# A change to a kernel

A Trainium2 kernel in Tile for eight cores. Each change is traced through the code before it is run; then its result is given, and at the end why.

## The inputs

From the reference program:

~~~python
kernel_name = 'mk_decoder_postln_d1_seqx_r8_0d24fe'
~~~

The reference program's inputs, by name, type and shape, before any split over the cores:

~~~text
x: bfloat16 [16, 100, 128]
ctx_1024: bfloat16 [16, 1444, 128]
L0_attn_Wh: bfloat16 [128, 128]
L0_attn_bh: bfloat16 [128]
L0_attn_Wq: bfloat16 [128, 128]
L0_attn_bq: bfloat16 [128]
L0_attn_Wk: bfloat16 [128, 128]
L0_attn_bk: bfloat16 [128]
L0_attn_Wv: bfloat16 [128, 128]
L0_attn_bv: bfloat16 [128]
L0_attn_beta: bfloat16 [128]
L0_attn_ln_w: bfloat16 [128]
L0_attn_ln_b: bfloat16 [128]
L0_attn_Wo: bfloat16 [128, 128]
L0_attn_bo: bfloat16 [128]
L0_xattn_qln_g: bfloat16 [128]
L0_xattn_qln_b: bfloat16 [128]
L0_xattn_kvln_g: bfloat16 [128]
L0_xattn_kvln_b: bfloat16 [128]
L0_xattn_Wq: bfloat16 [128, 128]
L0_xattn_Wk: bfloat16 [128, 128]
L0_xattn_Wv: bfloat16 [128, 128]
L0_xattn_Wg: bfloat16 [128, 128]
L0_xattn_bg: bfloat16 [128]
L0_xattn_Wo: bfloat16 [128, 128]
L0_ffn_Wr: bfloat16 [128, 8]
L0_ffn_Wg: bfloat16 [8, 128, 512]
L0_ffn_Wu: bfloat16 [8, 128, 512]
L0_ffn_Wd: bfloat16 [8, 512, 128]
~~~

## The kernel

This version passes the check below.

~~~python
import math
import numpy as np
import ml_dtypes
import concourse.tile as tile
from concourse import bass, mybir
N_CORES = 8
NB = 2
NQ = 100
C = 128
NH = 16
KEYS = 1444
NT = 11
REM = KEYS - NT * 128
NE = 8
HID = 512
EPS = 1e-5
HALF = 8 * NQ
DEPTH_SCALE = 1.0 / math.sqrt(12)
F32 = mybir.dt.float32
BF16 = mybir.dt.bfloat16
ALU = mybir.AluOpType
ACT = mybir.ActivationFunctionType
C_ID = 0
C_M144 = 128
C_HM = C_M144 + 144
C_END = C_HM + 4
def _consts():
    a = np.zeros((128, C_END), np.float32)
    a[:, C_ID:C_ID + 128] = np.eye(128)
    j = np.arange(128)
    a[:, C_M144:C_M144 + 128] = (j[:, None] % NH) == (j[None, :] % NH)
    a[:, C_M144 + 128:C_M144 + 144] = (j[:, None] % NH) == np.arange(NH)[None, :]
    for i in range(4):
        a[:, C_HM + i] = ((j % 32) // 8) == i
    return a.astype(ml_dtypes.bfloat16)
def input_shard_spec():
    ax = ("core_a", "core_b", "hbm")
    return {"x": (ax, None, None), "ctx_1024": (ax, None, None)}
def kernel(tc, ins, outs):
    nc = tc.nc
    x, ctx, out = ins["x"], ins["ctx_1024"], outs[0]
    V, S, G, T = nc.vector, nc.scalar, nc.gpsimd, nc.tensor
    consts_d = nc.inline_tensor(_consts())
    from contextlib import ExitStack
    with ExitStack() as es:
        cp = es.enter_context(tc.sbuf_pool(name="cp", bufs=1))
        wk = es.enter_context(tc.sbuf_pool(name="wk", bufs=2))
        pp = es.enter_context(tc.sbuf_pool(name="pp", bufs=4))
        ps = es.enter_context(tc.psum_pool(name="ps", bufs=2))
        def row(name):
            return ins[name][:].unsqueeze(0)
        def col(name):
            return ins[name][:].unsqueeze(1)
        xs = cp.tile([NQ, NB, C], BF16, name="xs")
        nc.sync.dma_start(out=xs[:], in_=x[:, :, :].rearrange("b n c -> n b c"))
        cst = cp.tile([128, C_END], BF16, name="cst")
        S.dma_start(out=cst[:], in_=consts_d[:])
        ident = cst[:, C_ID:C_ID + 128]
        m144 = cst[:, C_M144:C_M144 + 144]
        hmask = cst[:, C_HM:C_HM + 4]
        brow = cp.tile([1, 7, 128], BF16, name="brow")
        BK, BQ, BV, BH, BETA, BO, BG = range(7)
        for i, nm in ((BK, "attn_bk"), (BV, "attn_bv"), (BQ, "attn_bq"), (BH, "attn_bh"), (BETA, "attn_beta")):
            G.dma_start(out=brow[:, i, :], in_=row("L0_" + nm))
        wkvh = cp.tile([128, 3, 128], BF16, name="wkvh")
        wq = cp.tile([128, 128], BF16, name="wq")
        xw = cp.tile([128, 5, 128], BF16, name="xw")
        XQ, XK, XV, XG, XO = range(5)
        cx = cp.tile([128, 23, C], BF16, name="cx")
        wo = cp.tile([128, 128], BF16, name="wo")
        lnw_b = cp.tile([NQ, 128], BF16, name="lnw_b")
        lnb_b = cp.tile([NQ, 128], BF16, name="lnb_b")
        lncol = cp.tile([128, 4], BF16, name="lncol")
        def load_ctx(b, t0, n, eng):
            s0 = 12 * b + t0
            eng.dma_start(out=cx[:, s0:s0 + n, :],
                          in_=ctx[b, 128 * t0:128 * (t0 + n), :].rearrange("(p t) d -> p t d", t=n))
        V.memset(cx[:, 11, :], 0.0)
        nc.sync.dma_start(out=wkvh[:, 0, :], in_=ins["L0_attn_Wk"][:, :])
        nc.sync.dma_start(out=wq[:], in_=ins["L0_attn_Wq"][:, :])
        nc.sync.dma_start(out=wkvh[:, 1, :], in_=ins["L0_attn_Wv"][:, :])
        load_ctx(0, 0, 4, nc.sync)
        nc.sync.dma_start(out=wkvh[:, 2, :], in_=ins["L0_attn_Wh"][:, :])
        nc.sync.dma_start(out=xw[:, XK, :], in_=ins["L0_xattn_Wk"][:, :])
        nc.sync.dma_start(out=xw[:, XQ, :], in_=ins["L0_xattn_Wq"][:, :])
        nc.sync.dma_start(out=lnw_b[:], in_=ins["L0_attn_ln_w"][:].partition_broadcast(NQ))
        nc.sync.dma_start(out=lnb_b[:], in_=ins["L0_attn_ln_b"][:].partition_broadcast(NQ))
        nc.sync.dma_start(out=xw[:, XV, :], in_=ins["L0_xattn_Wv"][:, :])
        for i, nm in enumerate(["kvln_g", "kvln_b", "qln_g", "qln_b"]):
            G.dma_start(out=lncol[:, i:i + 1], in_=col("L0_xattn_" + nm))
        G.dma_start(out=brow[:, BO, :], in_=row("L0_attn_bo"))
        G.dma_start(out=brow[:, BG, :], in_=row("L0_xattn_bg"))
        nc.sync.dma_start(out=wo[:], in_=ins["L0_attn_Wo"][:, :])
        load_ctx(0, 4, 7, nc.sync)
        nc.sync.dma_start(out=xw[:, XG, :], in_=ins["L0_xattn_Wg"][:, :])
        nc.sync.dma_start(out=xw[:, XO, :], in_=ins["L0_xattn_Wo"][:, :])
        nc.sync.dma_start(out=cx[0:REM, 11, :], in_=ctx[0, 128 * NT:KEYS, :])
        nc.sync.dma_start(out=cx[64:64 + REM, 11, :], in_=ctx[1, 128 * NT:KEYS, :])
        load_ctx(1, 0, 11, nc.sync)
        wr = cp.tile([128, NE], BF16, name="wr")
        nc.sync.dma_start(out=wr[:], in_=ins["L0_ffn_Wr"][:, :])
        wg = cp.tile([128, NE, HID], BF16, name="wg")
        wu = cp.tile([128, NE, HID], BF16, name="wu")
        wd = cp.tile([128, NE, HID], BF16, name="wd")
        for h in range(2):
            e = slice(4 * h, 4 * h + 4)
            nc.sync.dma_start(out=wg[:, e, :], in_=ins["L0_ffn_Wg"][e].rearrange("e c h -> c e h"))
            nc.sync.dma_start(out=wu[:, e, :], in_=ins["L0_ffn_Wu"][e].rearrange("e c h -> c e h"))
            nc.sync.dma_start(out=wd[:, e, :].rearrange("p e (t c) -> p e t c", t=4),
                              in_=ins["L0_ffn_Wd"][e].rearrange("e (p t) c -> p e t c", t=4))
        ones = cp.tile([1, 2 * NQ], BF16, name="ones")
        V.memset(ones[:], 1.0)
        vo = cp.tile([NQ, NB, 144], BF16, name="vo")
        V.memset(vo[:, :, 128:144], 1.0)
        tw = cp.tile([1, 4], F32, name="tw")
        S.activation(tw[:, 0:1], ones[:, 0:1], ACT.Sigmoid)
        vext = cp.tile([128, 24, NH, 9], BF16, name="vext")
        V.memset(vext[:, 0:11, :, 8], 1.0)
        V.memset(vext[:, 12:23, :, 8], 1.0)
        for s_, k0 in ((11, 0), (23, 64)):
            G.memset(vext[:, s_, :, :], 0.0)
            G.memset(vext[k0:k0 + REM, s_, :, 8], 1.0)
        xhT = cp.tile([128, 23, 128], BF16, name="xhT")
        neghalf = cp.tile([128, 4], F32, name="neghalf")
        V.memset(neghalf[:], -0.5)
        epsc = cp.tile([128, 2], F32, name="epsc")
        V.memset(epsc[:, 0:1], EPS)
        V.memset(epsc[:, 1:2], EPS * EPS / (1.0 + EPS))
        Pb = [cp.tile([128, HALF + 28], BF16, name="P%d" % i) for i in range(4)]
        for i in range(4):
            G.memset(Pb[i][:, HALF:HALF + 28], 0.0)
        def psm(nm="mm", shape=(128, 512), dt=F32):
            return ps.tile(list(shape), dt, name=nm, tag="mm", bufs=3)
        def pss():
            return ps.tile([128, 2, 512], F32, name="ss", tag="ss")
        def bn(src, nm):
            st = wk.tile([NQ, 6], F32, name="st" + nm)
            mv = wk.tile([NQ, 2], F32, name="mv" + nm)
            V.bn_stats(st[:], src)
            V.bn_aggr(mv[:], st[:])
            return mv
        def rsqrt(dst, var, eps):
            p, n = var.shape[0], var.shape[1]
            ve = wk.tile([128, 4], F32, name="ve")
            G.tensor_scalar_add(ve[0:p, 0:n], var, eps)
            G.tensor_tensor(out=dst, in0=ve[0:p, 0:n], in1=neghalf[0:p, 0:n], op=ALU.pow)
        xT = cp.tile([128, NB, NQ], BF16, name="xT")
        ks = cp.tile([NQ, NB, 128], BF16, name="ks")
        qT = cp.tile([128, NB, NQ], BF16, name="qT")
        hw = cp.tile([NQ, NB, 128], F32, name="hw")
        hb = cp.tile([NQ, NB, 128], F32, name="hb")
        wkm = cp.tile([128, 4, 128], BF16, name="wkm")
        A = cp.tile([128, 4, 512], BF16, name="A")
        wT = cp.tile([128, 3, 128], BF16, name="wT")
        lnf = cp.tile([128, 4], F32, name="lnf")
        Us = [cp.tile([128, NH * NQ], BF16, name="U%d" % b) for b in range(NB)]
        x1s = [cp.tile([NQ, 128], F32, name="x1_%d" % b) for b in range(NB)]
        gates = [cp.tile([NQ, 128], F32, name="gate%d" % b) for b in range(NB)]
        x2s = [cp.tile([NQ, 128], F32, name="x2_%d" % b) for b in range(NB)]
        x2bs = [cp.tile([NQ, 128], BF16, name="x2b_%d" % b) for b in range(NB)]
        x2Ts = [cp.tile([128, NQ], BF16, name="x2T_%d" % b) for b in range(NB)]
        xcs = [cp.tile([128, NE, NQ], BF16, name="xc_%d" % b) for b in range(NB)]
        D = {}
        def phase_a(b):
            xb = xs[:, b, :]
            p2 = psm()
            T.matmul(p2[:, 0:144], lhsT=ks[:, b, :], rhs=vo[:, b, :], start=True, stop=True)
            M = wk.tile([128, 144], BF16, name="M")
            V.tensor_mul(M[:], p2[:, 0:144], m144)
            yield "kv"
            p3 = psm()
            T.matmul(p3[0:NQ, 0:144], lhsT=qT[:, b, :], rhs=M[:], start=True, stop=True)
            yield "num"
            r = wk.tile([NQ, 16], F32, name="rden")
            V.reciprocal(r[:], p3[0:NQ, 128:144])
            at = wk.tile([NQ, 128], F32, name="at")
            V.tensor_mul(at[:].rearrange("p (m h) -> p m h", h=NH),
                         p3[0:NQ, 0:128].rearrange("p (m h) -> p m h", h=NH),
                         r[:].unsqueeze(1).to_broadcast([NQ, 8, NH]))
            mv = bn(at[:], "a")
            rs = wk.tile([NQ, 1], F32, name="rsa")
            rsqrt(rs[:], mv[:, 1:2], EPS)
            yield "stat"
            V.scalar_tensor_tensor(at[:], in0=at[:], scalar=mv[:, 0:1], in1=hw[:, b, :],
                                   op0=ALU.subtract, op1=ALU.mult)
            yield "stt"
            if b:
                yield
            gt = wk.tile([NQ, 128], BF16, name="gt")
            V.scalar_tensor_tensor(gt[:], in0=at[:], scalar=rs[:], in1=hb[:, b, :], op0=ALU.mult, op1=ALU.add)
            yield "gt"
            if b:
                yield
            p4 = psm()
            T.matmul(p4[0:NQ, 0:128], lhsT=ones[:, 0:NQ], rhs=brow[:, BO, :], start=True, stop=False)
            pg = psm("gTp", (128, NQ), BF16)
            T.transpose(pg[:], gt[:], ident[0:NQ, 0:NQ])
            yield "T"
            gT = wk.tile([128, NQ], BF16, name="gT")
            V.tensor_copy(gT[:], pg[:])
            yield "gT"
            if b:
                yield
            T.matmul(p4[0:NQ, 0:128], lhsT=gT[:], rhs=wo[:], start=False, stop=True)
            yield "wo"
            y = wk.tile([NQ, 128], F32, name="ya")
            V.scalar_tensor_tensor(y[:], in0=p4[0:NQ, 0:128], scalar=0.0, in1=xb, op0=ALU.max, op1=ALU.add)
            mv = bn(y[:], "b")
            r2 = wk.tile([NQ, 2], F32, name="r2")
            rsqrt(r2[:, 0:1], mv[:, 1:2], EPS * EPS / (1.0 + EPS))
            rsqrt(r2[:, 1:2], mv[:, 1:2], EPS)
            yield "stat2"
            if b:
                yield
                yield
            z = wk.tile([NQ, 128], BF16, name="z")
            V.tensor_scalar(z[:], y[:], mv[:, 0:1], r2[:, 0:1], op0=ALU.subtract, op1=ALU.mult)
            yield "z"
            if b:
                yield
            pz = psm("zTp", (128, NQ), BF16)
            T.transpose(pz[:], z[:], ident[0:NQ, 0:NQ])
            yield "zT"
            qn = wk.tile([128, NQ], BF16, name="qn")
            V.tensor_scalar(qn[:], pz[:], lnf[:, 2:3], lnf[:, 3:4], op0=ALU.mult, op1=ALU.add)
            D["a", b] = (y, mv, r2, qn)
            yield "qn"
        def make_u(b):
            qn = D["a", b][3]
            U = Us[b]
            if b == 0:
                ups = []
                for gp in range(2):
                    u2 = pss()
                    for g2 in range(2):
                        g = 2 * gp + g2
                        for i in range(4):
                            T.matmul(u2[:, g2, NQ * i:NQ * i + NQ], lhsT=A[:, g, 128 * i:128 * i + 128], rhs=qn[:],
                                     start=True, stop=True)
                    ups.append(u2)
                for gp in range(2):
                    V.tensor_copy(U[:, 800 * gp:800 * gp + 400], ups[gp][:, 0, 0:400])
                    S.copy(out=U[:, 800 * gp + 400:800 * gp + 800], in_=ups[gp][:, 1, 0:400])
                yield
                return
            for g in range(4):
                up = psm()
                for i in range(4):
                    T.matmul(up[:, NQ * i:NQ * i + NQ], lhsT=A[:, g, 128 * i:128 * i + 128], rhs=qn[:],
                             start=True, stop=True)
                V.tensor_copy(U[:, 400 * g:400 * g + 400], up[:, 0:400])
                yield
        def phase_b(b):
            y, mv, r2, qn = D["a", b]
            V.tensor_scalar(x1s[b][:], y[:], mv[:, 0:1], r2[:, 1:2], op0=ALU.subtract, op1=ALU.mult)
            p6 = psm()
            T.matmul(p6[0:NQ, 0:128], lhsT=ones[:, 0:NQ], rhs=brow[:, BG, :], start=True, stop=False)
            T.matmul(p6[0:NQ, 0:128], lhsT=qn[:], rhs=wT[:, 1, :], start=False, stop=True)
            yield
            yield
            S.activation(gates[b][:], p6[0:NQ, 0:128], ACT.Tanh, scale=0.5)
            G.tensor_scalar(gates[b][:], gates[b][:], 1.0, 0.5, op0=ALU.add, op1=ALU.mult)
            yield
        groups = [(0, 4), (4, 4), (8, 4), (12, 4), (16, 4), (20, 3)]
        def pbn(gi, t):
            t0, n = groups[gi]
            if t == 0:
                D["p", gi] = (wk.tile([128, 4, 6], F32, name="cst6"), wk.tile([128, 4, 2], F32, name="cmv", bufs=3),
                              wk.tile([128, 4], F32, name="crs", bufs=3))
            if t < n:
                V.bn_stats(D["p", gi][0][:, t, :], cx[:, t0 + t, :])
        def paggr(gi):
            t0, n = groups[gi]
            st, mv, rs = D["p", gi]
            for t in range(n):
                V.bn_aggr(mv[:, t, :], st[:, t, :])
            rsqrt(rs[:, 0:n], mv[:, 0:n, 1], EPS)
        def pnorm(gi, half):
            t0, n = groups[gi]
            st, mv, rs = D["p", gi]
            if half == 0:
                D["xh", gi] = wk.tile([128, 4, 128], BF16, name="xh")
            xh = D["xh", gi]
            for t in range(2 * half, min(n, 2 * half + 2)):
                V.tensor_scalar(xh[:, t, :], cx[:, t0 + t, :], mv[:, t, 0:1], rs[:, t:t + 1],
                                op0=ALU.subtract, op1=ALU.mult)
        def ptrans(gi):
            t0, n = groups[gi]
            pt = psm("xhTp", (128, 4, 128), BF16)
            for t in range(n):
                T.transpose(pt[:, t, :], D["xh", gi][:, t, :], ident)
            V.tensor_scalar(xhT[:, t0:t0 + n, :], pt[:, 0:n, :], lnf[:, 0:1], lnf[:, 1:2],
                            op0=ALU.mult, op1=ALU.add)
            if gi == 2:
                V.memset(xhT[:, 11, REM:64], 0.0)
                V.memset(xhT[:, 11, 64 + REM:128], 0.0)
        def vproj(gi):
            t0, n = groups[gi]
            pv = psm()
            for t in range(n):
                T.matmul(pv[:, 128 * t:128 * t + 128], lhsT=xhT[:, t0 + t, :], rhs=wT[:, 0, :], start=True, stop=True)
            m = 3 if gi == 2 else n
            V.tensor_copy(vext[:, t0:t0 + m, :, 0:8],
                          pv[:, 0:128 * m].rearrange("p (t h e) -> p t h e", h=NH, e=8))
            if gi == 2:
                for s_, k0 in ((11, 0), (23, 64)):
                    V.tensor_copy(vext[k0:k0 + REM, s_, :, 0:8],
                                  pv[k0:k0 + REM, 384:512].rearrange("p (h e) -> p h e", e=8))
        SC = 1.0 / math.sqrt(8.0)
        def score(k, slot, half, parts):
            P = Pb[k % 4]
            sp = pss()
            for g2 in range(2):
                c0 = HALF * half + 400 * g2
                for (b, k0, kn) in parts:
                    T.matmul(sp[k0:k0 + kn, g2, 0:400], lhsT=xhT[:, slot, k0:k0 + kn],
                             rhs=Us[b][:, c0:c0 + 400], start=True, stop=True, tile_position=(0, k0))
            S.activation(P[:, 0:HALF].rearrange("p (g c) -> p g c", g=2), sp[:, :, 0:400], ACT.Exp, scale=SC)
        def apply(k, slot, half, parts):
            P = Pb[k % 4]
            for (b, k0, kn) in parts:
                vs = 23 if k0 else slot
                for h in range(8):
                    hh = 8 * half + h
                    T.matmul(acc[:, b, 9 * hh:9 * hh + 9], lhsT=P[:, NQ * h:NQ * h + 128],
                             rhs=vext[:, vs, hh, :], start=(k == 0 and h == 0),
                             stop=(slot == (11 if b == 0 else 22)), skip_group_check=True)
        def layernorm(y, dsts):
            mv = bn(y, "c")
            rs = wk.tile([NQ, 1], F32, name="rsc")
            rsqrt(rs[:], mv[:, 1:2], EPS)
            yield 2
            for d in dsts:
                V.tensor_scalar(d, y, mv[:, 0:1], rs[:], op0=ALU.subtract, op1=ALU.mult)
        def post_attn(b):
            t9 = acc[0:NQ, b, :].rearrange("q (h e) -> q h e", e=9)
            r = wk.tile([NQ, NH], F32, name="rx")
            V.reciprocal(r[:], t9[:, :, 8])
            yg = wk.tile([NQ, NH, 8], F32, name="yg")
            V.tensor_mul(yg[:], t9[:, :, 0:8], r[:].unsqueeze(2).to_broadcast([NQ, NH, 8]))
            yb = wk.tile([NQ, 128], BF16, name="yb")
            V.tensor_mul(yb[:], yg[:].rearrange("q h e -> q (h e)"), gates[b][:])
            yield 1
            py = psm("yTp", (128, NQ), BF16)
            T.transpose(py[:], yb[:], ident[0:NQ, 0:NQ])
            yield 0
            yT = wk.tile([128, NQ], BF16, name="yT")
            V.tensor_copy(yT[:], py[:])
            yield 1
            po = psm()
            T.matmul(po[0:NQ, 0:128], lhsT=yT[:], rhs=wT[:, 2, :], start=True, stop=True)
            yield 0
            y = wk.tile([NQ, 128], F32, name="yx")
            V.tensor_add(y[:], po[0:NQ, 0:128], x1s[b][:])
            yield from layernorm(y[:], [x2bs[b][:], x2s[b][:]])
            yield 1
        def route(b):
            px = psm("x2Tp", (128, NQ), BF16)
            T.transpose(px[:], x2bs[b][:], ident[0:NQ, 0:NQ])
            yield 0
            V.tensor_copy(x2Ts[b][:], px[:])
            yield 1
            pr = psm()
            T.matmul(pr[0:NQ, 0:NE], lhsT=x2Ts[b][:], rhs=wr[:], start=True, stop=True)
            yield 0
            mx = wk.tile([NQ, 8], F32, name="mx")
            V.max(mx[:], pr[0:NQ, 0:NE])
            nm = wk.tile([NQ, 1], F32, name="nmx")
            V.tensor_scalar(nm[:], mx[:, 0:1], mx[:, 1:2], -0.5, op0=ALU.add, op1=ALU.mult)
            mk = wk.tile([NQ, NE], F32, name="mk")
            V.tensor_scalar(mk[:], pr[0:NQ, 0:NE], mx[:, 1:2], 0.5 * DEPTH_SCALE, op0=ALU.is_ge, op1=ALU.mult)
            yield 1
            th = wk.tile([NQ, NE], F32, name="th")
            S.activation(th[:], pr[0:NQ, 0:NE], ACT.Tanh, bias=nm[:])
            yield 1
            cw = wk.tile([NQ, NE], BF16, name="cw")
            V.scalar_tensor_tensor(cw[:], in0=th[:], scalar=1.0, in1=mk[:], op0=ALU.add, op1=ALU.mult)
            dg = wk.tile([NQ, NE, NQ], BF16, name="dg")
            for k in range(2):
                V.tensor_mul(dg[:, 4 * k:4 * k + 4, :], ident[0:NQ, 0:NQ].unsqueeze(1).to_broadcast([NQ, 4, NQ]),
                             cw[:, 4 * k:4 * k + 4].unsqueeze(2).to_broadcast([NQ, 4, NQ]))
                yield 1
                pc = psm()
                T.matmul(pc[:, 0:400], lhsT=x2bs[b][:], rhs=dg[:, 4 * k:4 * k + 4, :].rearrange("q e n -> q (e n)"),
                         start=True, stop=True)
                yield 0
                dst = xcs[b][:, 4 * k:4 * k + 4, :].rearrange("c e n -> c (e n)")
                if b == 1:
                    S.copy(out=dst, in_=pc[:, 0:400])
                else:
                    V.tensor_copy(dst, pc[:, 0:400])
                yield 1
        def lagged(g):
            for lag in g:
                for _ in range((lag or 0) + 1):
                    yield
        mine = [cp.tile([NQ, C], BF16, name="mine%d" % b) for b in range(NB)]
        def ffn(b):
            xT2, xc = x2Ts[b], xcs[b]
            po = psm("facc")
            hs = {}
            def gu(e):
                pgu = pss()
                for t in range(4):
                    T.matmul(pgu[:, 0, NQ * t:NQ * t + NQ], lhsT=wg[:, e, t::4], rhs=xT2[:], start=True, stop=True)
                for t in range(4):
                    T.matmul(pgu[:, 1, NQ * t:NQ * t + NQ], lhsT=wu[:, e, t::4], rhs=xc[:, e, :], start=True, stop=True)
                sg = wk.tile([128, 400], BF16, name="sg")
                S.activation(sg[:], pgu[:, 0, 0:400], ACT.Silu)
                hh = wk.tile([128, 400], BF16, name="hh")
                V.tensor_mul(hh[:], sg[:], pgu[:, 1, 0:400])
                hs[e] = hh
            def down(e):
                for t in range(4):
                    T.matmul(po[0:NQ, 0:128], lhsT=hs[e][:, NQ * t:NQ * t + NQ], rhs=wd[:, e, 128 * t:128 * t + 128],
                             start=(e == 0 and t == 0), stop=(e == NE - 1 and t == 3))
            for e in range(NE):
                gu(e)
                yield
                if e:
                    down(e - 1)
            yield
            down(NE - 1)
            y = wk.tile([NQ, 128], F32, name="yf")
            V.tensor_add(y[:], po[0:NQ, 0:128], x2s[b][:])
            yield from layernorm(y[:], [mine[b][:]])
            yield
        def weights_a():
            G.tensor_mul(wkm[:], xw[:, XK, :].unsqueeze(1).to_broadcast([128, 4, 128]),
                         hmask.unsqueeze(2).to_broadcast([128, 4, 128]))
            G.tensor_copy(lnf[:], lncol[:])
            G.tensor_scalar_mul(lnf[:, 2:3], lnf[:, 2:3], (1.0 + EPS) ** -0.5)
        def weights_b():
            pas = []
            for gp in range(2):
                pa = pss()
                for g2 in range(2):
                    g = 2 * gp + g2
                    T.matmul(pa[:, g2, :], lhsT=xw[32 * g:32 * g + 32, XQ, :],
                             rhs=wkm[32 * g:32 * g + 32, :, :].rearrange("p i d -> p (i d)"),
                             start=True, stop=True, tile_position=(32 * g, 0))
                pas.append(pa)
            for gp in range(2):
                S.copy(out=A[:, 2 * gp:2 * gp + 2, :], in_=pas[gp][:])
        def weights_c():
            pt = psm("wTp", (128, 3, 128), BF16)
            for k, i in enumerate((XV, XG, XO)):
                T.transpose(pt[:, k, :], xw[:, i, :], ident)
            S.copy(out=wT[:], in_=pt[:])
        def pull(g, n=1):
            for _ in range(n):
                if next(g, "end") == "end":
                    return
        def chain(*gs):
            for g in gs:
                yield from g
        man = es.enter_context(tc.manual_schedule())
        ptx = psm("xTp", (128, NB, NQ), BF16)
        for b in range(NB):
            T.transpose(ptx[:, b, :], xs[:, b, :], ident[0:NQ, 0:NQ])
        V.tensor_copy(xT[:], ptx[:])
        pkv = [pss() for b in range(NB)]
        def proj(b, i, wi, rows):
            o = pkv[b][0:NQ, 0 if i < 2 else 1, 128 * (i % 2):128 * (i % 2) + 128]
            T.matmul(o, lhsT=xT[:, b, :], rhs=wkvh[:, wi, :], start=True, stop=False)
            for j, rr in enumerate(rows):
                T.matmul(o, lhsT=ones[:, 0:NQ], rhs=brow[:, rr, :], start=False, stop=(j == len(rows) - 1))
            return o
        ko = proj(0, 0, 0, [BK])
        S.activation(ks[:, 0, :], ko, ACT.Sigmoid)
        vp = psm("vp")
        T.matmul(vp[0:NQ, 0:128], lhsT=xT[:, 0, :], rhs=wkvh[:, 1, :], start=True, stop=False)
        T.matmul(vp[0:NQ, 0:128], lhsT=ones[:, 0:NQ], rhs=brow[:, BV, :], start=False, stop=True)
        V.tensor_copy(vo[:, 0, 0:128], vp[0:NQ, 0:128])
        pq = psm("pq")
        T.matmul(pq[:, 0:200], lhsT=wq[:], rhs=xT[:].rearrange("c b q -> c (b q)"), start=True, stop=False)
        T.matmul(pq[:, 0:200], lhsT=brow[:, BQ, :], rhs=ones[:], start=False, stop=True)
        S.activation(qT[:].rearrange("c b q -> c (b q)"), pq[:, 0:200], ACT.Sigmoid)
        a0 = phase_a(0)
        pull(a0)
        k1 = proj(1, 0, 0, [BK])
        S.activation(ks[:, 1, :], k1, ACT.Sigmoid)
        weights_a()
        S.activation(tw[:, 1:2], epsc[0:1, 0:1], ACT.Tanh)
        pbn(0, 0)
        pull(a0)
        h0 = proj(0, 3, 2, [BH, BETA])
        pull(a0)
        v1 = proj(1, 2, 1, [BV])
        S.copy(out=vo[:, 1, 0:128], in_=v1)
        V.tensor_mul(hw[:, 0, :], h0, lnw_b[:])
        pull(a0)
        V.tensor_mul(hb[:, 0, :], h0, lnb_b[:])
        h1 = proj(1, 3, 2, [BH, BETA])
        weights_c()
        pbn(0, 1)
        pull(a0)
        pull(a0)
        pbn(0, 2)
        pbn(0, 3)
        pull(a0)
        pull(a0)
        weights_b()
        paggr(0)
        pull(a0)
        V.tensor_mul(hw[:, 1, :], h1, lnw_b[:])
        V.tensor_mul(hb[:, 1, :], h1, lnb_b[:])
        pbn(1, 0)
        pbn(1, 1)
        pull(a0)
        pull(a0)
        pnorm(0, 0)
        pull(a0)
        pnorm(0, 1)
        for _ in make_u(0):
            pass
        ptrans(0)
        a1 = phase_a(1)
        pull(a1)
        pbn(1, 2)
        pbn(1, 3)
        paggr(1)
        acc = ps.tile([128, 2, 144], F32, name="acc", tag="acc", bufs=1)
        steps = []
        for t in range(NT):
            for half in range(2):
                steps.append((t, half, [(0, 0, 128)]))
        for half in range(2):
            steps.append((11, half, [(0, 0, 64), (1, 64, 64)]))
        for t in range(NT):
            for half in range(2):
                steps.append((12 + t, half, [(1, 0, 128)]))
        streamB = chain(a1, make_u(1))
        b0, b1 = phase_b(0), phase_b(1)
        streamC = lagged(chain(post_attn(0), route(0)))
        for k, st in enumerate(steps):
            score(k, *st)
            if k >= 2:
                apply(k - 2, *steps[k - 2])
            if k == 0:
                vproj(0)
            pull(streamB)
            if 3 <= k < 6:
                pull(b0)
            if 25 <= k < 28:
                pull(b1)
            for g in range(1, 6):
                j = k - 8 * g
                if g > 1 and -14 <= j < -10:
                    pbn(g, j + 14)
                if g > 1 and j == -10:
                    paggr(g)
                if j in (-7, -6):
                    pnorm(g, j + 7)
                if j == -4:
                    ptrans(g)
                if j == -1:
                    vproj(g)
            if k >= 26:
                pull(streamC)
        for k in (44, 45):
            apply(k, *steps[k])
        pull(streamB, 100)
        pull(streamC, 100)
        S.activation(tw[:, 3:4], epsc[0:1, 0:1], ACT.Silu)
        f0 = ffn(0)
        c1 = chain(post_attn(1), route(1))
        pull(c1)
        for _ in range(14):
            pull(f0)
            pull(c1)
        pull(c1, 100)
        pull(f0, 100)
        f1 = ffn(1)
        pull(f1, 100)
        every = [cp.tile([NQ, N_CORES, C], BF16, name="every%d" % b) for b in range(NB)]
        for b in range(NB):
            with tc.collective(replica_groups=[list(range(8))], shared_outs=[every[b][:]], sems=1) as cc:
                (recv,) = cc.sems
                cc.remote_dma_broadcast_einops(every[b][:], mine[b][:], remote_sem=recv, repeat="R p f -> S p R f")
                cc.wait_inc(recv, 16, acquire=[every[b][:]])
            nc.sync.dma_start(out=out[b::2, :, :].rearrange("r n c -> n r c"), in_=every[b][:])
~~~

## The check

Each version is built for the chip and then run in the instruction-level simulator with its race detector on. The run must end, and the outputs must be finite and agree with the reference within bounds. A version can fail by a data race, a semaphore race, a deadlock, NaN or inf, wrong values, a read of memory that it has not written, or a refusal by the build. The simulator fills memory that was never written with NaN and refuses most reads of bytes that still belong to an earlier tile. Tile gives a tile its slot at its first write; tiles of one tag take their slots in the order in which the code first writes them, while other ready work may be reordered; a deadlock over slots is found when the kernel is built.

## Change 1, to the kernel above

~~~diff
--- before.py
+++ after.py
@@ -130,7 +130,9 @@
         for i in range(4):
             G.memset(Pb[i][:, HALF:HALF + 28], 0.0)
         def psm(nm="mm", shape=(128, 512), dt=F32):
-            return ps.tile(list(shape), dt, name=nm, tag="mm", bufs=3)
+            return ps.tile(list(shape), dt, name=nm, tag="mm", bufs=2)
+        def psp(nm="pp", shape=(128, 512), dt=F32):
+            return ps.tile(list(shape), dt, name=nm, tag="pp", bufs=1)
         def pss():
             return ps.tile([128, 2, 512], F32, name="ss", tag="ss")
         def bn(src, nm):
@@ -149,11 +151,12 @@
         qT = cp.tile([128, NB, NQ], BF16, name="qT")
         hw = cp.tile([NQ, NB, 128], F32, name="hw")
         hb = cp.tile([NQ, NB, 128], F32, name="hb")
+        hmf = cp.tile([128, 4], F32, name="hmf")
         wkm = cp.tile([128, 4, 128], BF16, name="wkm")
         A = cp.tile([128, 4, 512], BF16, name="A")
         wT = cp.tile([128, 3, 128], BF16, name="wT")
         lnf = cp.tile([128, 4], F32, name="lnf")
-        Us = [cp.tile([128, NH * NQ], BF16, name="U%d" % b) for b in range(NB)]
+        Us = [[cp.tile([128, 400], BF16, name="U%d%d" % (b, g)) for g in range(4)] for b in range(NB)]
         x1s = [cp.tile([NQ, 128], F32, name="x1_%d" % b) for b in range(NB)]
         gates = [cp.tile([NQ, 128], F32, name="gate%d" % b) for b in range(NB)]
         x2s = [cp.tile([NQ, 128], F32, name="x2_%d" % b) for b in range(NB)]
@@ -185,12 +188,16 @@
                                    op0=ALU.subtract, op1=ALU.mult)
             yield "stt"
             if b:
+                weights_c([1, 2])
                 yield
             gt = wk.tile([NQ, 128], BF16, name="gt")
             V.scalar_tensor_tensor(gt[:], in0=at[:], scalar=rs[:], in1=hb[:, b, :], op0=ALU.mult, op1=ALU.add)
             yield "gt"
             if b:
-                yield
+                pb = phase_b(0)
+                pull(pb)
+                yield
+                pull(pb, 5)
             p4 = psm()
             T.matmul(p4[0:NQ, 0:128], lhsT=ones[:, 0:NQ], rhs=brow[:, BO, :], start=True, stop=False)
             pg = psm("gTp", (128, NQ), BF16)
@@ -227,28 +234,17 @@
             yield "qn"
         def make_u(b):
             qn = D["a", b][3]
-            U = Us[b]
-            if b == 0:
-                ups = []
-                for gp in range(2):
-                    u2 = pss()
-                    for g2 in range(2):
-                        g = 2 * gp + g2
-                        for i in range(4):
-                            T.matmul(u2[:, g2, NQ * i:NQ * i + NQ], lhsT=A[:, g, 128 * i:128 * i + 128], rhs=qn[:],
-                                     start=True, stop=True)
-                    ups.append(u2)
-                for gp in range(2):
-                    V.tensor_copy(U[:, 800 * gp:800 * gp + 400], ups[gp][:, 0, 0:400])
-                    S.copy(out=U[:, 800 * gp + 400:800 * gp + 800], in_=ups[gp][:, 1, 0:400])
-                yield
-                return
+            ups = []
             for g in range(4):
-                up = psm()
+                up = psm()[:] if g < 2 or b else u2[:, g % 2, :]
                 for i in range(4):
                     T.matmul(up[:, NQ * i:NQ * i + NQ], lhsT=A[:, g, 128 * i:128 * i + 128], rhs=qn[:],
                              start=True, stop=True)
-                V.tensor_copy(U[:, 400 * g:400 * g + 400], up[:, 0:400])
+                if b == 0 and g % 2 == 0:
+                    u2 = pss()
+                    S.copy(out=Us[b][g][:], in_=up[:, 0:400])
+                else:
+                    V.tensor_copy(Us[b][g][:], up[:, 0:400])
                 yield
         def phase_b(b):
             y, mv, r2, qn = D["a", b]
@@ -261,7 +257,7 @@
             S.activation(gates[b][:], p6[0:NQ, 0:128], ACT.Tanh, scale=0.5)
             G.tensor_scalar(gates[b][:], gates[b][:], 1.0, 0.5, op0=ALU.add, op1=ALU.mult)
             yield
-        groups = [(0, 4), (4, 4), (8, 4), (12, 4), (16, 4), (20, 3)]
+        groups = {0: (0, 2), 6: (2, 2), 1: (4, 4), 2: (8, 4), 3: (12, 4), 4: (16, 4), 5: (20, 3)}
         def pbn(gi, t):
             t0, n = groups[gi]
             if t == 0:
@@ -286,19 +282,23 @@
                                 op0=ALU.subtract, op1=ALU.mult)
         def ptrans(gi):
             t0, n = groups[gi]
-            pt = psm("xhTp", (128, 4, 128), BF16)
+            pt = psp("xhTp", (128, 4, 128), BF16)
             for t in range(n):
                 T.transpose(pt[:, t, :], D["xh", gi][:, t, :], ident)
-            V.tensor_scalar(xhT[:, t0:t0 + n, :], pt[:, 0:n, :], lnf[:, 0:1], lnf[:, 1:2],
-                            op0=ALU.mult, op1=ALU.add)
-            if gi == 2:
-                V.memset(xhT[:, 11, REM:64], 0.0)
-                V.memset(xhT[:, 11, 64 + REM:128], 0.0)
+                if t == n - 1:
+                    V.tensor_scalar(xhT[:, t0:t0 + n, :], pt[:, 0:n, :], lnf[:, 0:1], lnf[:, 1:2],
+                                    op0=ALU.mult, op1=ALU.add)
+                    if gi == 2:
+                        V.memset(xhT[:, 11, REM:64], 0.0)
+                        V.memset(xhT[:, 11, 64 + REM:128], 0.0)
+                yield
         def vproj(gi):
             t0, n = groups[gi]
-            pv = psm()
+            pv = psp()
             for t in range(n):
                 T.matmul(pv[:, 128 * t:128 * t + 128], lhsT=xhT[:, t0 + t, :], rhs=wT[:, 0, :], start=True, stop=True)
+                if t < n - 1:
+                    yield
             m = 3 if gi == 2 else n
             V.tensor_copy(vext[:, t0:t0 + m, :, 0:8],
                           pv[:, 0:128 * m].rearrange("p (t h e) -> p t h e", h=NH, e=8))
@@ -306,15 +306,15 @@
                 for s_, k0 in ((11, 0), (23, 64)):
                     V.tensor_copy(vext[k0:k0 + REM, s_, :, 0:8],
                                   pv[k0:k0 + REM, 384:512].rearrange("p (h e) -> p h e", e=8))
+            yield
         SC = 1.0 / math.sqrt(8.0)
         def score(k, slot, half, parts):
             P = Pb[k % 4]
             sp = pss()
             for g2 in range(2):
-                c0 = HALF * half + 400 * g2
                 for (b, k0, kn) in parts:
                     T.matmul(sp[k0:k0 + kn, g2, 0:400], lhsT=xhT[:, slot, k0:k0 + kn],
-                             rhs=Us[b][:, c0:c0 + 400], start=True, stop=True, tile_position=(0, k0))
+                             rhs=Us[b][2 * half + g2][:], start=True, stop=True, tile_position=(0, k0))
             S.activation(P[:, 0:HALF].rearrange("p (g c) -> p g c", g=2), sp[:, :, 0:400], ACT.Exp, scale=SC)
         def apply(k, slot, half, parts):
             P = Pb[k % 4]
@@ -426,12 +426,9 @@
             yield from layernorm(y[:], [mine[b][:]])
             yield
         def weights_a():
-            G.tensor_mul(wkm[:], xw[:, XK, :].unsqueeze(1).to_broadcast([128, 4, 128]),
-                         hmask.unsqueeze(2).to_broadcast([128, 4, 128]))
-            G.tensor_copy(lnf[:], lncol[:])
-            G.tensor_scalar_mul(lnf[:, 2:3], lnf[:, 2:3], (1.0 + EPS) ** -0.5)
+            for i in range(4):
+                S.mul(wkm[:, i, :], xw[:, XK, :], hmf[:, i:i + 1])
         def weights_b():
-            pas = []
             for gp in range(2):
                 pa = pss()
                 for g2 in range(2):
@@ -439,14 +436,12 @@
                     T.matmul(pa[:, g2, :], lhsT=xw[32 * g:32 * g + 32, XQ, :],
                              rhs=wkm[32 * g:32 * g + 32, :, :].rearrange("p i d -> p (i d)"),
                              start=True, stop=True, tile_position=(32 * g, 0))
-                pas.append(pa)
-            for gp in range(2):
-                S.copy(out=A[:, 2 * gp:2 * gp + 2, :], in_=pas[gp][:])
-        def weights_c():
+                S.copy(out=A[:, 2 * gp:2 * gp + 2, :], in_=pa[:])
+        def weights_c(ks_):
             pt = psm("wTp", (128, 3, 128), BF16)
-            for k, i in enumerate((XV, XG, XO)):
-                T.transpose(pt[:, k, :], xw[:, i, :], ident)
-            S.copy(out=wT[:], in_=pt[:])
+            for k in ks_:
+                T.transpose(pt[:, k, :], xw[:, (XV, XG, XO)[k], :], ident)
+            S.copy(out=wT[:, ks_[0]:ks_[-1] + 1, :], in_=pt[:, ks_[0]:ks_[-1] + 1, :])
         def pull(g, n=1):
             for _ in range(n):
                 if next(g, "end") == "end":
@@ -455,6 +450,7 @@
             for g in gs:
                 yield from g
         man = es.enter_context(tc.manual_schedule())
+        V.tensor_copy(hmf[:], hmask)
         ptx = psm("xTp", (128, NB, NQ), BF16)
         for b in range(NB):
             T.transpose(ptx[:, b, :], xs[:, b, :], ident[0:NQ, 0:NQ])
@@ -480,46 +476,49 @@
         pull(a0)
         k1 = proj(1, 0, 0, [BK])
         S.activation(ks[:, 1, :], k1, ACT.Sigmoid)
+        S.activation(tw[:, 1:2], epsc[0:1, 0:1], ACT.Exp)
         weights_a()
-        S.activation(tw[:, 1:2], epsc[0:1, 0:1], ACT.Tanh)
         pbn(0, 0)
+        pbn(0, 1)
         pull(a0)
         h0 = proj(0, 3, 2, [BH, BETA])
         pull(a0)
+        V.tensor_mul(hw[:, 0, :], h0, lnw_b[:])
+        pull(a0)
+        V.tensor_mul(hb[:, 0, :], h0, lnb_b[:])
+        paggr(0)
         v1 = proj(1, 2, 1, [BV])
         S.copy(out=vo[:, 1, 0:128], in_=v1)
-        V.tensor_mul(hw[:, 0, :], h0, lnw_b[:])
-        pull(a0)
-        V.tensor_mul(hb[:, 0, :], h0, lnb_b[:])
         h1 = proj(1, 3, 2, [BH, BETA])
-        weights_c()
-        pbn(0, 1)
-        pull(a0)
-        pull(a0)
-        pbn(0, 2)
-        pbn(0, 3)
-        pull(a0)
-        pull(a0)
+        pull(a0)
+        pull(a0)
+        pbn(6, 0)
+        pull(a0)
+        pull(a0)
+        pbn(6, 1)
+        weights_c([0])
         weights_b()
-        paggr(0)
-        pull(a0)
+        pull(a0)
+        G.tensor_copy(lnf[:], lncol[:])
+        G.tensor_scalar_mul(lnf[:, 2:3], lnf[:, 2:3], (1.0 + EPS) ** -0.5)
         V.tensor_mul(hw[:, 1, :], h1, lnw_b[:])
         V.tensor_mul(hb[:, 1, :], h1, lnb_b[:])
-        pbn(1, 0)
-        pbn(1, 1)
-        pull(a0)
-        pull(a0)
         pnorm(0, 0)
         pull(a0)
-        pnorm(0, 1)
+        pull(a0)
+        paggr(6)
+        pull(a0)
+        for _ in ptrans(0):
+            pass
         for _ in make_u(0):
             pass
-        ptrans(0)
         a1 = phase_a(1)
         pull(a1)
-        pbn(1, 2)
-        pbn(1, 3)
+        pnorm(6, 0)
+        for _ in range(4):
+            pbn(1, _)
         paggr(1)
+        pull(a1)
         acc = ps.tile([128, 2, 144], F32, name="acc", tag="acc", bufs=1)
         steps = []
         for t in range(NT):
@@ -530,38 +529,44 @@
         for t in range(NT):
             for half in range(2):
                 steps.append((12 + t, half, [(1, 0, 128)]))
-        streamB = chain(a1, make_u(1))
-        b0, b1 = phase_b(0), phase_b(1)
-        streamC = lagged(chain(post_attn(0), route(0)))
+        fill = {}
+        def at(k, g, n=100):
+            for i in range(k, k + n):
+                fill.setdefault(i, []).append(g)
+        def call(f, *args):
+            f(*args)
+            yield
+        def twice(g):
+            while next(g, "end") != "end":
+                next(g, "end")
+                yield
+        at(0, twice(ptrans(6)), 1)
+        at(1, twice(vproj(0)), 1)
+        at(2, twice(vproj(6)), 1)
+        at(0, chain(a1, make_u(1)))
+        at(24, phase_b(1))
+        for g in range(1, 6):
+            j = 8 * g
+            if g > 1:
+                for t in range(4):
+                    at(j - 16 + t, call(pbn, g, t), 1)
+                at(j - 12, call(paggr, g), 1)
+            at(j - 9 if g > 1 else 0, call(pnorm, g, 0), 1)
+            at(j - 8 if g > 1 else 1, call(pnorm, g, 1), 1)
+            at(j - 6 if g > 1 else 3, ptrans(g), 4)
+            at(j - 2 if g > 1 else 7, vproj(g) if g > 1 else twice(vproj(g)), 4)
+        at(26, lagged(chain(post_attn(0), route(0))))
         for k, st in enumerate(steps):
             score(k, *st)
             if k >= 2:
                 apply(k - 2, *steps[k - 2])
-            if k == 0:
-                vproj(0)
-            pull(streamB)
-            if 3 <= k < 6:
-                pull(b0)
-            if 25 <= k < 28:
-                pull(b1)
-            for g in range(1, 6):
-                j = k - 8 * g
-                if g > 1 and -14 <= j < -10:
-                    pbn(g, j + 14)
-                if g > 1 and j == -10:
-                    paggr(g)
-                if j in (-7, -6):
-                    pnorm(g, j + 7)
-                if j == -4:
-                    ptrans(g)
-                if j == -1:
-                    vproj(g)
-            if k >= 26:
-                pull(streamC)
+            for g in fill.get(k, []):
+                pull(g)
         for k in (44, 45):
             apply(k, *steps[k])
-        pull(streamB, 100)
-        pull(streamC, 100)
+        for k in range(46, 90):
+            for g in fill.get(k, []):
+                pull(g)
         S.activation(tw[:, 3:4], epsc[0:1, 0:1], ACT.Silu)
         f0 = ffn(0)
         c1 = chain(post_attn(1), route(1))
~~~

### Trace

**Step 1. The hunks in order.**
- `psm`: tag "mm" goes from 3 to 2 bufs. New `psp`: tag "pp", 1 buf.
- New SBUF tile `hmf` [128,4] F32. `Us` becomes four [128,400] tiles per batch.
- `phase_a(1)` now calls `weights_c([1, 2])` and drives `phase_b(0)`.
- `make_u(0)` uses two psm tiles and two pss tiles, one bank of each pss.
- `groups` becomes a dict. Old group 0 splits into 0 (slots 0,1) and 6 (slots 2,3).
- `ptrans` and `vproj` become generators on `psp`. `score` indexes `Us[b][2 * half + g2]`.
- `weights_a` moves to `S.mul`. `weights_b` copies each pair at once. `weights_c` takes a list.
- The prologue is reordered, and the main loop uses a `fill` table.

**Step 2. PSUM space.** mm takes 2 banks, pp 1, ss 2×2 = 4 and acc 1, which makes 8. That equals the eight banks per partition. Each "pp" tile is at most 512 fp32, one bank. SBUF growth is 16 bytes plus padding.

**Step 3. `hmf` and `S.mul`.** `V.tensor_copy(hmf[:], hmask)` comes first after `manual_schedule`, so the bytes exist before `weights_a`. `S.mul(wkm[:, i, :], xw[:, XK, :], hmf[:, i:i + 1])` has a [128,1] fp32 scale. The Trainium skill's ScalarE page lets an ACTIVATE take its scale as a per-partition pointer, so the operand is legal for the engine. The four trips cover all of `wkm`, with the same product as before.

**Step 4. Is a0 still fed in order?** Its yields are kv, num, stat, stt, gt, T, gT, wo, stat2, z, zT, qn.
- Pull 3 is stat. `hw[:, 0, :]` is written, then pull 4 (stt) reads it.
- `hb[:, 0, :]` is written, then pull 5 (gt) reads it.
- Pull 9 (stat2) comes after `weights_b`, and `lnf` is written next.
- Pull 12 (qn) reads `lnf[:, 2:3]`. There are exactly twelve pulls, and `make_u(0)` then finds `D["a", 0]`.
- `ptrans(0)` also follows `lnf`.

**Step 5. Can two mm slots deadlock in the prologue?** The order is ptx, vp, pq, p2, p3, p4, pg, wTp, pz, up0, up1, then p2 and p3 of batch 1.
- pq waits for the `xT` copy, p2 for the `vo` copy and p3 for the `qT` activation. All of these are issued earlier.
- p4 and pg are live together, and the `gT` copy frees pg. wTp is written after pulls 7 and 8, so it takes pg's slot while p4 awaits stat2.
- pz follows stat2. No moment holds three tiles.

**Step 6. ss slots.** `pkv[0]` is freed by the `hb[:, 0, :]` multiply, before `weights_b`. The first `pa` takes that slot. The second waits for either the first's `S.copy`, now issued before it, or `pkv[1]`'s last read, the `hb[:, 1, :]` multiply, whose inputs come from earlier matmuls. Neither depends on the waiting matmul.

**Step 7. `make_u` and the rebinding of `u2`.** Could g = 2 read the wrong tile?
- For b = 0, g = 0 writes a psm tile, binds `u2` to pss tile X, and copies `up`.
- g = 2 sets `up` to X's bank 0, runs its matmuls, and only then rebinds `u2` to Y. The copy reads `up`, still X.
- g = 3 uses Y's bank 1. Only written columns are read.
- For b = 1, `g < 2 or b` is always true, so the unbound `u2` is never touched.
- The old column `800*half + 400*g2` is block `2*half + g2`, so `score` matches.

**Step 8. `wT` parts.** Part 0 (XV) is copied in the prologue, before any `vproj`. Parts 1 and 2 are made in a1 right after "stt". `phase_b(0)`, which reads `wT[:, 1, :]`, is first pulled after "gt". `post_attn`, which reads part 2, is first pulled at k = 26. Each copy covers `ks_[0]:ks_[-1] + 1`, exactly the transposed range.

**Step 9. `phase_b(0)` inside a1.** The first pull writes p6. `pull(pb, 5)` passes the second yield, issues Tanh and the gate, and ends. Only then are p4 and pg written, so p6's reader precedes them. Its y, mv, r2 and qn are the older of two bufs, and a1 writes its own y later, in the other slot.

**Step 10. streamB timing.** a1 has 18 yields, and two are consumed before the loop. From k = 0 (stat), qn falls at k = 15 and `make_u(1)` at k = 16 to 19. `Us[1]` is first read at k = 22. `phase_b(1)` starts at k = 24, so `D["a", 1]` exists.

**Step 11. Keys and values by step.**
- Group 6: `twice(ptrans(6))` does both transposes and the evacuation at k = 0. Slot 2 is scored at k = 4.
- `vproj(0)` completes at k = 1, and apply of slot 0 is at k = 2. `vproj(6)` completes at k = 2, and slot 2 is applied at k = 6.
- Group 1: ptrans at 3 to 6, score at 8; vproj at 7 and 8, apply at 10.
- Group 2: ptrans 10 to 13, score 16; vproj 14 to 17, apply 18. The pad memsets ride with the evacuation.
- Group 3: 18 to 21 before 24; 22 to 25 before 26.
- Group 5: 34 to 36 before 40; vproj 38 to 40, apply 42.

No read precedes its writer.

**Step 12. The single pp slot.** Its uses are pt0, pt6 (0), pv0 (1), pv6 (2), pt1 (3-6), pv1 (7-8), pt2 (10-13), pv2 (14-17) and so on. Each ends with its Vector read before the next write, and the ranges never overlap. Matmuls with start=True into other columns of the bank clear bits, not data, as the PSUM page says.

**Step 13. Statistics tiles.** cst6 has two bufs: group 1 needs group 0's `paggr(0)`, done, and group 2 at k = 0 needs `paggr(6)`, done. cmv and crs have three: group 2 first writes at k = 4, after `pnorm(0, 0)`. xh has two: group 1 at k = 0 needs `ptrans(0)`, done; group 2 at k = 7 needs `ptrans(6)`, k = 0.

**Step 14. Tail with two mm slots.** `facc` is held through ffn(0), leaving one slot for c1. c1's py, po, px, pr, pc, pc are each read before the next is written. At down(0) only py and facc are live. streamC needs about 29 pulls from k = 26, ending near 55, and the drain runs to 89. `post_attn(0)` starts after apply of steps 22 and 23, at k = 24 and 25.

**Step 15. Weighing.** No fault was met. The riskiest change is cutting mm to two slots with `facc` or p4 held; the sequential c1 reads, and the Tanh issued by `pull(pb, 5)` before p4, close it. A small doubt remains over how `S.mul` accepts its pointer scale. The forecast is that the version passes.

Verdict before the run: it passes the check (chance of passing: 88 in 100).

### Result

The version passed the check.

## Why change 1 passed

A near version deadlocked:

~~~text
concourse.bass_interp.DeadlockException: Deadlock detected!
Tile pp_401 (needed by I-402, InstMatmult from kernel.py::299) is waiting for a slot of tag 'pp' (without tag= or offset=, a tile's tag is its name) of pool 'ps' (bufs=1); all of that tag's slots are held by xhTp_399.
If the tiles on a line above must be live at the same time, raise bufs= for their tag or give some of them another tag.
Core 0, ins I-423, InstMatmult from kernel.py::316 deadlocked waiting for instruction I-402, InstMatmult from kernel.py::299 to start in instruction I-423
[cut]
~~~

From that version to this one:

~~~diff
--- before.py
+++ after.py
@@ -537,7 +537,11 @@
             f(*args)
             yield
-        at(0, ptrans(6), 2)
-        at(0, vproj(0), 2)
-        at(2, vproj(6), 2)
+        def twice(g):
+            while next(g, "end") != "end":
+                next(g, "end")
+                yield
+        at(0, twice(ptrans(6)), 1)
+        at(1, twice(vproj(0)), 1)
+        at(2, twice(vproj(6)), 1)
         at(0, chain(a1, make_u(1)))
         at(24, phase_b(1))
@@ -550,6 +554,6 @@
             at(j - 9 if g > 1 else 0, call(pnorm, g, 0), 1)
             at(j - 8 if g > 1 else 1, call(pnorm, g, 1), 1)
-            at(j - 6, ptrans(g), 4)
-            at(j - 2, vproj(g), 4)
+            at(j - 6 if g > 1 else 3, ptrans(g), 4)
+            at(j - 2 if g > 1 else 7, vproj(g) if g > 1 else twice(vproj(g)), 4)
         at(26, lagged(chain(post_attn(0), route(0))))
         for k, st in enumerate(steps):
~~~

The easiest break was the new tag "pp", which has `bufs=1` and serves both `ptrans` and `vproj`, now generators that can stop between two PE instructions.

A `xhTp` tile gives up its slot only after the Vector read that follows its last transpose. The code order under `tc.manual_schedule()` must therefore put all of that tile's transposes before the first write of the next "pp" tile.

`at(0, twice(ptrans(6)), 1)` does this. One pull takes both yields of group 6, hence both transposes and the `V.tensor_scalar` that empties the bank. `at(1, twice(vproj(0)), 1)` starts one step later.

The near version had `at(0, ptrans(6), 2)` and `at(0, vproj(0), 2)`. At k=0 the first transpose was issued, and `vproj(0)` then wrote a second "pp" tile. The message says the same: `pp_401` (I-402) waits for a slot held by `xhTp_399`. The freeing transpose stood behind I-402 on the PE, and I-423 waits for I-402 to start; it is likely a later `score` matmul.

The deciding rule comes from code and message: with one slot under a manual schedule, nothing that a tile's last reader needs may stand behind the next tile's first write on the same engine.

On a chip. No chip run of this version is shown, and a pass in the simulator leaves that open.

The trace in hindsight. Steps 11 and 12 decided it: `twice(ptrans(6))` completes at k=0, `vproj(0)` at 1, `vproj(6)` at 2, then group 1 at 3-6 and 7-8, so the "pp" uses are disjoint.

Recounts agree: eight banks (2+1+4+1); twelve pulls of a0; 18 yields of a1 with `qn` at k=15 and `make_u(1)` at 16 to 19, before k=22; 29 pulls for streamC (11 in `post_attn`, 18 in `route`), ending at k=54 with the drain running to 89.

The result settles the open doubt of step 15, that the build accepts `S.mul` with the `hmf` column. Step 12 named the disjoint ranges but did not state that interleaving the two generators would deadlock.

To carry over. When PSUM producers become generators sharing a one-slot tag under a manual schedule, list the pulls step by step. Check that each tile's last reader is issued before the next tile of that tag is first written.
